# A change to a kernel

A Trainium2 kernel in raw Bass. Each change is traced through the code before it is run; then its result is given, and at the end why.

## The inputs

From the reference program:

~~~python
kernel_name = 'mk_adj_resnorm_d2_adj_r2_0a1044'
~~~

The reference program's inputs, by name, type and shape:

~~~text
x: float32 [128, 128, 128]
adj: float32 [128, 128]
L0_gnn_Wg0: float32 [128, 128]
L0_gnn_bg0: float32 [128]
L0_gnn_Wg1: float32 [128, 128]
L0_gnn_bg1: float32 [128]
L0_gnn_Wih: float32 [4, 512, 128]
L0_gnn_Whh: float32 [4, 512, 128]
L0_gnn_bih: float32 [4, 512]
L0_gnn_bhh: float32 [4, 512]
L1_gnn_W: float32 [3, 128, 128]
L1_gnn_bias: float32 [128]
~~~

## The kernel

This version passes the check below. Lines that stand in the diff are not repeated here, as marked.

~~~python
import concourse.bass as bass
from concourse import mybir
from contextlib import ExitStack
B, T, D = 128, 128, 128
LEVELS = 4
CB = 16
CHUNKS = B // CB
CT = CB * T
STREAMS = 2
SB = CB // STREAMS
BANK = 512
# ... lines 12 to 64 stand in the diff
def adds(stage):
# ... lines 66 to 75 stand in the diff
        self.start = before.end() if before else dict.fromkeys(NAMES, 0)
        self.before = before
        self.through = []
        now = dict(self.start)
        for stage in stages:
            for name, n in adds(stage).items():
# ... lines 82 to 93 stand in the diff
    segs.append(Segment(body(True, True), CHUNKS - 2, 1, segs[-1]))
    segs.append(Segment(body(False, True), 1, CHUNKS - 1, segs[-1]))
    segs.append(Segment(EPILOGUE, 1, CHUNKS, segs[-1]))
    return segs
def build(nc, x, adj_t, w_ih, w_hh, b_ih, b_hh, wg0, bg0, wg1, bg1, w_l1, b_l1, out):
    fp32, fp16 = mybir.dt.float32, mybir.dt.float16
    ALU, ACT = mybir.AluOpType, mybir.ActivationFunctionType
    segments = make_segments()
    ctx = ExitStack()
    with ctx:
        def sb(name, shape, dt=fp32):
            return ctx.enter_context(nc.sbuf_tensor(name, shape, dt))
        def sem(name):
            return ctx.enter_context(nc.semaphore(name))
        adj_sb = sb("adj_sb", [T, T])
        adj3 = sb("adj3", [T, 3, T])
        wg0_sb = sb("wg0_sb", [D, D])
        wg1_sb = sb("wg1_sb", [D, D])
        wl1_sb = sb("wl1_sb", [D, 3, D])
        wih_sb = sb("wih_sb", [D, LEVELS, 4, D])
        whh_sb = sb("whh_sb", [D, LEVELS - 1, 4, D])
        wih_hi = sb("wih_hi", [D, LEVELS - 1, 4, D], fp16)
        wih_lo = sb("wih_lo", [D, LEVELS - 1, 4, D], fp16)
        whh_hi = sb("whh_hi", [D, LEVELS - 1, 4, D], fp16)
        whh_lo = sb("whh_lo", [D, LEVELS - 1, 4, D], fp16)
        bih_sb = sb("bih_sb", [D, LEVELS, 4])
        bhh_sb = sb("bhh_sb", [D, LEVELS, 4])
        gate_bias = sb("gate_bias", [D, LEVELS, 4])
        bg0_rows = sb("bg0_rows", [T, D])
        bg1_rows = sb("bg1_rows", [T, D])
        bl1_rows = sb("bl1_rows", [T, D])
        bias1 = sb("bias1", [D, T])
        neg_bias1 = sb("neg_bias1", [D, T])
        bias2 = sb("bias2", [T, D])
        ident = sb("ident", [D, D], fp16)
        minus_half = sb("minus_half", [T, CB])
        xg = sb("xg", [T, CB, D])
        xr = sb("xr", [T, CB, D])
        z = sb("z", [D, CB, T])
        h1 = sb("h1", [D, CB, T])
        y = sb("y", [T, CB, D])
        h2 = sb("h2", [D, CB, T])
        h_hi = sb("h_hi", [D, CB, T], fp16)
        h_lo = sb("h_lo", [D, CB, T], fp16)
        u = sb("u", [T, CB, D])
        xn = sb("xn", [T, CB, D])
        r = sb("r", [T, CB, D])
        zk = sb("zk", [D, CB, 3, T])
        v = sb("v", [T, CB, D])
        stats = sb("stats", [T, CB, 6])
# ... lines 144 to 158 stand in the diff
        masks_made = sem("masks_made")
        split_done = sem("split_done")
        bias_ps = sem("bias_ps")
        bias_made = sem("bias_made")
# ... lines 163 to 176 stand in the diff
                    for k, stage in enumerate(seg.stages):
                        run(seg, None, k, stage)
                else:
                    with eng.Fori(0, seg.turns) as n:
                        for k, stage in enumerate(seg.stages):
# ... lines 182 to 187 stand in the diff
            _, p, s, stream, part = stage
            if p == 1:
                b0 = stream * SB + part * (BANK // T)
                return arr[:, b0:b0 + BANK // T, :]
            n = T // p
            part_of = arr[:, stream * SB:(stream + 1) * SB, 0:n * p]
            return part_of.rearrange("h b (w s) -> h b w s", s=p)[:, :, :, s]
        def shaped(ap, stage):
            return ap[:, 0:windows(stage)].rearrange("h (b w) -> h b w", w=T // stage[1])
        block = ctx.enter_context(nc.Block())
        @block.sync
        def _(sp):
            for dst, src in ((adj_sb[:, :], adj_t), (wg0_sb[:, :], wg0), (bg0_rows[:, :], bg0),
                             (wg1_sb[:, :], wg1), (bg1_rows[:, :], bg1)):
                sp.dma_start(dst, src).then_inc(w_loaded, 16)
            def run(seg, n, k, stage):
                chunk = seg.chunk if n is None else n + seg.chunk
                if stage == ("loadx",):
                    ahead = 0 if seg is segments[0] else 1
                    if ahead:
                        sp.wait_ge(S["z_ready"], value(seg, n, "z_ready"))
                    sp.dma_start(xg[:, :, :], x[:, bass.ds((chunk + ahead) * CB, CB), :]
                                 ).then_inc(S["xg_loaded"], 16)
                elif stage == ("loadr",):
# ... lines 212 to 218 stand in the diff
            first = segments[0]
            run(first, None, 0, first.stages[0])
            for dst, src in ((wih_sb[:, :, :, :], w_ih), (bih_sb[:, :, :], b_ih), (bhh_sb[:, :, :], b_hh),
                             (whh_sb[:, :, :, :], w_hh), (wl1_sb[:, :, :], w_l1), (bl1_rows[:, :], b_l1)):
                sp.dma_start(dst, src).then_inc(more_loaded, 16)
            for seg in segments[1:]:
                if seg.turns == 1:
                    for k, stage in enumerate(seg.stages):
                        run(seg, None, k, stage)
                else:
                    with sp.Fori(0, seg.turns) as n:
                        for k, stage in enumerate(seg.stages):
                            run(seg, n, k, stage)
            sp.wait_ge(S["stored"], segments[-1].end()["stored"])
        FIRST_LOADS, MORE_LOADS = 5 * 16, 6 * 16
        @block.gpsimd
        def _(pool):
            nc.gpsimd.memset(ident[:, :], 0.0).then_inc(masks_made, 1)
            nc.gpsimd.memset(minus_half[:, :], -0.5).then_inc(masks_made, 1)
            pool.wait_ge(masks_made, 1)
            nc.gpsimd.affine_select(out=ident[:, :], in_=ident[:, :], compare_op=ALU.not_equal, fill=1.0,
                                    base=0, pattern=[[-1, D]], channel_multiplier=1).then_inc(masks_made, 1)
            pool.wait_ge(w_loaded, FIRST_LOADS)
            for part, (op, sign) in enumerate(((ALU.is_equal, 1), (ALU.is_gt, 1), (ALU.is_gt, -1))):
                nc.gpsimd.affine_select(out=adj3[:, part, :], in_=adj_sb[:, :], compare_op=op, fill=0.0,
                                        base=0, pattern=[[-sign, T]],
# ... lines 245 to 253 stand in the diff
        @block.scalar
        def _(act):
            def run(seg, n, k, stage):
# ... lines 257 to 307 stand in the diff
            nc.vector.tensor_tensor(out=gate_bias[:, :, :], in0=bih_sb[:, :, :], in1=bhh_sb[:, :, :],
                                    op=ALU.add).then_inc(split_done, 1)
            pairs = ((wih_sb[:, 1:LEVELS, :, :], wih_hi, wih_lo), (whh_sb[:, :, :, :], whh_hi, whh_lo))
            flat = "k p g n -> k (p g n)"
            for w, hi, lo in pairs:
                nc.vector.tensor_scalar(hi[:, :, :, :].rearrange(flat), w.rearrange(flat), WSCALE, None,
                                        ALU.mult).then_inc(split_done, 1)
            dve.wait_ge(split_done, 3)
            for w, hi, lo in pairs:
                nc.vector.scalar_tensor_tensor(out=lo[:, :, :, :].rearrange(flat), in0=w.rearrange(flat),
                                               scalar=WSCALE, in1=hi[:, :, :, :].rearrange(flat),
                                               op0=ALU.mult, op1=ALU.subtract).then_inc(split_done, 1)
            dve.wait_ge(split_done, 5)
            nc.vector.memset(mean[:, :], 0.0).then_inc(split_done, 1)
            dve.wait_ge(split_done, 6)
            def variances(seg, n, k):
                base = value(seg, n, "dve_order", k) - 5
                count = [0]
                def link(ins, wait=True):
                    count[0] += 1
                    ins.then_inc(S["dve_order"], 1)
                    if wait:
                        dve.wait_ge(S["dve_order"], base + count[0])
                dve.wait_ge(S["stats_ready"], value(seg, n, "stats_ready", k))
                even, odd = stats[:, :, 1], stats[:, :, 4]
                link(nc.vector.tensor_tensor(out=diff[:, :], in0=even, in1=odd, op=ALU.subtract), False)
                link(nc.vector.tensor_tensor(out=mean[:, :], in0=even, in1=odd, op=ALU.add), False)
                link(nc.vector.tensor_tensor(out=var[:, :], in0=stats[:, :, 2], in1=stats[:, :, 5], op=ALU.add))
                link(nc.vector.tensor_tensor(out=diff[:, :], in0=diff[:, :], in1=diff[:, :], op=ALU.mult), False)
                link(nc.vector.tensor_scalar(var[:, :], var[:, :], 1.0 / D, EPS, ALU.mult, ALU.add))
                nc.vector.scalar_tensor_tensor(out=var[:, :], in0=diff[:, :], scalar=0.25, in1=var[:, :],
# ... lines 339 to 364 stand in the diff
                    dve.wait_ge(S[name], value(seg, n, name, k))
                    for b in range(4 * stage[1], 4 * stage[1] + 4):
                        last = nc.vector.bn_stats(stats[:, b, :], src[:, b, :])
# ... lines 368 to 379 stand in the diff
                elif kind == "O":
                    b0 = stage[1] * SB
# ... lines 382 to 396 stand in the diff
                    if kind == "H":
                        pass
                    elif s == 0:
                        nc.vector.tensor_tensor(out=c, in0=g_[GI], in1=g_[GG], op=ALU.mult).then_inc(S["c_ready"], 1)
                    else:
                        nc.vector.tensor_tensor(out=g_[GG], in0=g_[GI], in1=g_[GG],
                                                op=ALU.mult).then_inc(S["dve_order"], 1)
                        dve.wait_ge(S["acts"], acts - 1)
                        nc.vector.tensor_tensor(out=c, in0=g_[GF], in1=c, op=ALU.mult).then_inc(S["dve_order"], 1)
                        dve.wait_ge(S["dve_order"], order)
                        nc.vector.tensor_tensor(out=c, in0=c, in1=g_[GG], op=ALU.add).then_inc(S["c_ready"], 1)
                    if kind == "L":
                        return
                    last_step = s == p - 1
                    if last_step:
                        hi, lo = positions(h_hi, stage), positions(h_lo, stage)
                    else:
                        hi, lo = shaped(prev_hi[stream], stage), shaped(prev_lo[stream], stage)
                    dve.wait_ge(S["acts"], acts)
                    dve.wait_ge(S["tanhc"], value(seg, n, "tanhc", k))
                    nc.vector.tensor_tensor(out=h, in0=g_[GO], in1=tc, op=ALU.mult).then_inc(S["dve_order"], 1)
                    dve.wait_ge(S["dve_order"], order - 1)
                    h = shaped(h_new[unit], stage)
                    nc.vector.tensor_copy(hi, h).then_inc(S["dve_order"], 1)
                    dve.wait_ge(S["dve_order"], order)
                    nc.vector.tensor_tensor(out=lo, in0=h, in1=hi, op=ALU.subtract).then_inc(S["h_done"], 1)
            walk(dve, run)
# ... lines 424 to 522 stand in the diff
                                             stop=True).then_inc(S["gates"], 1)
            pe.wait_ge(masks_made, 6)
            pe.wait_ge(split_done, 6)
            pe.wait_ge(more_loaded, MORE_LOADS)
            walk(pe, run)
def kernel(**inputs):
    import numpy as np
    import concourse.bacc as bacc
    from concourse.bass_utils import run_bass_kernel_spmd
    def f(a):
        return np.asarray(a)
    ih, hh = f(inputs["L0_gnn_Wih"]), f(inputs["L0_gnn_Whh"])
    rows = lambda a: np.broadcast_to(f(a)[None, :], (T, D))
    arrays = {
        "x": f(inputs["x"]).transpose(1, 0, 2),
        "adj_t": f(inputs["adj"]).T,
        "w_ih": ih.reshape(LEVELS, 4, D, D).transpose(3, 0, 1, 2),
        "w_hh": hh.reshape(LEVELS, 4, D, D)[1:].transpose(3, 0, 1, 2),
        "b_ih": f(inputs["L0_gnn_bih"]).reshape(LEVELS, 4, D).transpose(2, 0, 1),
        "b_hh": f(inputs["L0_gnn_bhh"]).reshape(LEVELS, 4, D).transpose(2, 0, 1),
        "wg0": f(inputs["L0_gnn_Wg0"]),
        "bg0": rows(inputs["L0_gnn_bg0"]),
        "wg1": f(inputs["L0_gnn_Wg1"]),
        "bg1": rows(inputs["L0_gnn_bg1"]),
        "w_l1": f(inputs["L1_gnn_W"]).transpose(1, 0, 2),
        "b_l1": rows(inputs["L1_gnn_bias"]),
    }
    nc = bacc.Bacc("TRN2", target_bir_lowering=False, num_devices=1)
    feeds, aps = {}, []
    for name, a in arrays.items():
        feeds[name] = np.ascontiguousarray(a)
        aps.append(nc.dram_tensor(name, a.shape, mybir.dt.float32, kind="ExternalInput").ap())
    out = nc.dram_tensor("out", (T, B, D), mybir.dt.float32, kind="ExternalOutput").ap()
    build(nc, *aps, out)
    got = run_bass_kernel_spmd(nc, [feeds], core_ids=[0]).results[0]["out"]
    return got.transpose(1, 0, 2)
~~~

## The check

Each version is built for the chip and then run in the instruction-level simulator with its race detector on. The run must end, and the outputs must be finite and agree with the reference within bounds. A version can fail by a data race, a semaphore race, a deadlock, NaN or inf, wrong values, a read of memory that it has not written, or a refusal by the build. The simulator fills memory that was never written with NaN and refuses most reads of bytes that still belong to an earlier tile.

## Change 1, to the kernel above

~~~diff
--- before.py
+++ after.py
@@ -12,53 +12,58 @@
 WSCALE = 64.0
 EPS = 1e-5
 GI, GF, GG, GO = range(4)
-def lstm(p, s, stream, part=0, between=()):
-    return [("L", p, s, stream, part), *between, ("H", p, s, stream, part)]
+def lstm(p, s, stream, *between):
+    return [("L", p, s, stream, 0), *between, ("H", p, s, stream, 0)]
 def gate_list(stage):
     return (GG, GI, GO) if stage[2] == 0 else (GG, GI, GF, GO)
 def body(gcn, post):
     def g(*name):
         return [name] if gcn else []
-    def q(*name):
-        return [name] if post else []
-    return (g("loadx")
-            + lstm(1, 0, 0, 0, q("T", 0)) + lstm(1, 0, 0, 1, q("T", 1)) + [("loadr",)]
-            + lstm(1, 0, 1, 0, q("stats1", 0)) + lstm(1, 0, 1, 1, q("stats1", 1))
-            + lstm(2, 0, 0, 0, q("stats1", 2)) + lstm(2, 0, 1, 0, q("stats1", 3) + q("var1"))
-            + lstm(2, 1, 0, 0, q("apply1", 0)) + q("apply1", 1) + lstm(2, 1, 1, 0, q("apply1", 2)) + q("apply1", 3)
-            + q("K", 0) + lstm(3, 0, 0, 0, q("bias", 0)) + q("K", 1) + lstm(3, 0, 1, 0, q("bias", 1)) + q("K", 2)
-            + lstm(3, 1, 0) + lstm(3, 1, 1) + q("K", 3)
-            + lstm(3, 2, 0) + q("O", 0) + lstm(3, 2, 1, 0, q("stats2", 0)) + g("gZ")
-            + lstm(4, 0, 0, 0, q("stats2", 1)) + q("O", 1) + lstm(4, 0, 1, 0, q("stats2", 2)) + g("gH1")
-            + lstm(4, 1, 0, 0, g("evH1", 0)) + g("evH1", 1) + lstm(4, 1, 1, 0, q("stats2", 3) + q("var2")) + g("gY")
-            + lstm(4, 2, 0, 0, g("evY", 0)) + g("evY", 1) + lstm(4, 2, 1, 0, q("apply2", 0)) + q("apply2", 1) + g("gH2")
-            + lstm(4, 3, 0, 0, q("apply2", 2)) + q("apply2", 3) + lstm(4, 3, 1) + q("store"))
-PROLOGUE = [("loadx",), ("gZ",), ("gH1",), ("evH1", 0), ("evH1", 1), ("gY",), ("evY", 0), ("evY", 1), ("gH2",)]
-EPILOGUE = ([("T", 0), ("T", 1)] + [("stats1", j) for j in range(4)] + [("var1",)] + [("apply1", 0), ("K", 0)]
-            + [("apply1", 1), ("K", 1)] + [("bias", 0), ("apply1", 2), ("K", 2)] + [("apply1", 3), ("K", 3)]
-            + [("bias", 1), ("O", 0), ("stats2", 0), ("stats2", 1), ("O", 1), ("stats2", 2), ("stats2", 3)]
-            + [("var2",)] + [("apply2", j) for j in range(4)] + [("store",)])
-ON_PE = ("gZ", "gH1", "gY", "gH2", "T", "K", "O", "L")
+    def q(name, *parts):
+        return [(name, part) for part in parts or (0,)] if post else []
+    level1 = (g("loadx") + [("L", 1, 0, 0, 0)] + q("T", 0) + [("L", 1, 0, 0, 1), ("H", 1, 0, 0, 0)]
+              + q("T", 1) + [("loadr",), ("L", 1, 0, 1, 0), ("H", 1, 0, 0, 1)] + q("stats1", 0)
+              + [("L", 1, 0, 1, 1), ("H", 1, 0, 1, 0)] + q("stats1", 1) + [("H", 1, 0, 1, 1)])
+    level2 = (lstm(2, 0, 0, *q("stats1", 2)) + g("gZ") + lstm(2, 0, 1, *q("stats1", 3)) + q("var1")
+              + lstm(2, 1, 0, *q("shift1"), *q("apply1", 0)) + q("apply1", 1, 2)
+              + lstm(2, 1, 1, *q("apply1", 3)) + q("apply1", 4, 5) + q("K", 0))
+    level3 = (lstm(3, 0, 0, *q("bias", 0), *q("apply1", 6)) + q("apply1", 7) + q("K", 1)
+              + lstm(3, 0, 1, *q("bias", 1)) + q("K", 2) + lstm(3, 1, 0) + g("gH1") + lstm(3, 1, 1) + q("K", 3)
+              + lstm(3, 2, 0) + q("O", 0) + lstm(3, 2, 1, *q("stats2", 0)))
+    level4 = (g("gY") + lstm(4, 0, 0, *q("stats2", 1)) + q("O", 1) + lstm(4, 0, 1, *q("stats2", 2))
+              + lstm(4, 1, 0, *q("stats2", 3)) + q("var2") + lstm(4, 1, 1) + q("shift2") + g("gH2")
+              + lstm(4, 2, 0, *q("apply2", 0)) + q("apply2", 1) + lstm(4, 2, 1, *q("apply2", 2)) + q("apply2", 3)
+              + lstm(4, 3, 0, *q("apply2", 4)) + q("apply2", 5) + lstm(4, 3, 1, *q("apply2", 6))
+              + q("apply2", 7) + q("store"))
+    return level1 + level2 + level3 + level4
+PROLOGUE = [("loadx",), ("gZ",), ("gH1",), ("gY",), ("gH2",)]
+EPILOGUE = ([("T", 0), ("T", 1)] + [("stats1", j) for j in range(4)] + [("var1", 0), ("shift1", 0)]
+            + [("apply1", 0), ("apply1", 1), ("K", 0), ("apply1", 2), ("apply1", 3), ("K", 1)]
+            + [("bias", 0), ("apply1", 4), ("apply1", 5), ("K", 2), ("O", 0), ("apply1", 6), ("apply1", 7), ("K", 3)]
+            + [("bias", 1), ("stats2", 0), ("stats2", 1), ("O", 1), ("stats2", 2), ("stats2", 3)]
+            + [("var2", 0), ("shift2", 0)] + [("apply2", j) for j in range(8)] + [("store", 0)])
+BANKS = {"gZ": 4, "gH1": 4, "gY": 4, "gH2": 4, "T": 2, "K": 4, "O": 2, "L": None}
 ADDS = {
     "loadx": {"xg_loaded": 16},
     "loadr": {"xr_loaded": 16},
-    "gZ": {"for_act": 1, "z_ready": 1},
-    "gH1": {"for_dve": 1},
-    "evH1": {"h1_ready": 1},
-    "gY": {"for_dve": 1},
-    "evY": {"y_ready": 1},
-    "gH2": {"for_act": 1, "h2_ready": 1},
+    "gZ": {"for_act": 1, "z_ready": 2},
+    "gH1": {"for_dve": 1, "h1_ready": 2},
+    "gY": {"for_dve": 1, "y_ready": 2},
+    "gH2": {"for_act": 1, "h2_ready": 2},
     "T": {"for_dve": 1, "u_ready": 1},
-    "K": {"for_act": 1, "zk_ready": 1},
+    "K": {"for_act": 1, "zk_ready": 2},
     "O": {"for_dve": 1, "v_ready": 1},
     "stats1": {"stats_ready": 1},
     "stats2": {"stats_ready": 1},
-    "var1": {"var_ready": 1, "shift_ready": 1, "rstd_ready": 1, "dve_order": 5},
-    "var2": {"var_ready": 1, "shift_ready": 1, "rstd_ready": 1, "dve_order": 5},
+    "var1": {"var_ready": 1, "rstd_ready": 1, "dve_order": 5},
+    "var2": {"var_ready": 1, "rstd_ready": 1, "dve_order": 5},
+    "shift1": {"shift_ready": 1},
+    "shift2": {"shift_ready": 1},
     "apply1": {"xn_ready": 1},
     "apply2": {"out_ready": 1},
     "bias": {"r_ready": 1},
     "store": {"stored": 16},
+    "H": {"tanhc": 1, "h_done": 1, "dve_order": 2},
 }
 READ_BY = {"gZ": "z_ready", "gH1": "h1_ready", "gY": "y_ready", "gH2": "h2_ready", "T": "u_ready",
            "K": "zk_ready", "O": "v_ready", "L": "acts"}
@@ -66,10 +71,8 @@
     if stage[0] == "L":
         n = len(gate_list(stage))
         return {"gates": n, "acts": n, "c_ready": 1, "dve_order": 2 if stage[2] else 0}
-    if stage[0] == "H":
-        return {"tanhc": 1, "h_done": 1, "dve_order": 2}
     return ADDS[stage[0]]
-NAMES = sorted({n for a in ADDS.values() for n in a} | set(adds(("L", 1, 1, 0, 0))) | set(adds(("H", 1, 1, 0, 0))))
+NAMES = sorted({n for a in ADDS.values() for n in a} | set(adds(("L", 1, 1, 0, 0))))
 class Segment:
     def __init__(self, stages, turns, chunk, before):
         self.stages, self.turns, self.chunk = stages, turns, chunk
@@ -82,12 +85,38 @@
                 now[name] += n
             self.through.append(dict(now))
         self.per_turn = {n: now[n] - self.start[n] for n in NAMES}
-        self.slots = [k for k, s in enumerate(stages) if s[0] in ON_PE]
-        assert len(self.slots) % 2 == 0
+        self.banks, self.users = {}, [[] for _ in range(8)]
+        at = 0
+        for k, stage in enumerate(stages):
+            if stage[0] not in BANKS:
+                continue
+            n = BANKS[stage[0]] or len(gate_list(stage))
+            at += BANKS[stage[0]] is not None and at % 2
+            self.banks[k] = [(at + j) % 8 for j in range(n)]
+            for j, bank in enumerate(self.banks[k]):
+                self.users[bank].append((k, j))
+            at += n
     def end(self):
         return {n: self.start[n] + self.turns * self.per_turn[n] for n in NAMES}
-    def half(self, k):
-        return self.slots.index(k) % 2
+    def read(self, k, j):
+        kind = self.stages[k][0]
+        name, of, n = READ_BY[kind], adds(self.stages[k]), len(self.banks[k])
+        return name, self.through[k][name] - of[name] + 1 + (j if kind == "L" else j // 2)
+    def last_reads(self, bank):
+        if not self.users[bank]:
+            return {}
+        name, at = self.read(*self.users[bank][-1])
+        return {name: self.start[name] + self.per_turn[name] - at}
+    def free(self, k, j):
+        bank = self.banks[k][j]
+        turn = self.users[bank].index((k, j))
+        if turn:
+            return [self.read(*self.users[bank][turn - 1])]
+        waits = {}
+        for seg in ([self.before] if self.before else []) + ([self] if self.turns > 1 else []):
+            for name, short in seg.last_reads(bank).items():
+                waits[name] = min(short, waits.get(name, short))
+        return [(name, self.start[name] - short) for name, short in sorted(waits.items())]
 def make_segments():
     segs = [Segment(PROLOGUE, 1, 0, None)]
     segs.append(Segment(body(True, False), 1, 0, segs[-1]))
@@ -144,15 +173,15 @@
         mean = sb("mean", [T, CB])
         diff = sb("diff", [T, CB])
         var = sb("var", [T, CB])
-        rstd = sb("rstd", [T, CB])
-        shift = sb("shift", [T, CB])
+        rstd = [sb(f"rstd{norm}", [T, CB]) for norm in (1, 2)]
+        shift = [sb(f"shift{norm}", [T, CB]) for norm in (1, 2)]
         gate = [[sb(f"gate{n}_{g}", [D, BANK]) for g in range(4)] for n in range(2)]
         tanh_c = [sb(f"tanh_c{n}", [D, BANK]) for n in range(2)]
         h_new = [sb(f"h_new{n}", [D, BANK]) for n in range(2)]
         cell = [sb(f"cell{a}", [D, BANK]) for a in range(STREAMS)]
         prev_hi = [sb(f"prev_hi{a}", [D, BANK], fp16) for a in range(STREAMS)]
         prev_lo = [sb(f"prev_lo{a}", [D, BANK], fp16) for a in range(STREAMS)]
-        ps = ctx.enter_context(nc.psum_tensor("ps", [128, 2, 4, BANK], fp32))
+        ps = ctx.enter_context(nc.psum_tensor("ps", [128, 8, BANK], fp32))
         S = {name: sem(name) for name in NAMES}
         w_loaded = sem("w_loaded")
         more_loaded = sem("more_loaded")
@@ -163,14 +192,9 @@
         def value(seg, n, name, k=None):
             at = seg.start[name] if k is None else seg.through[k][name]
             return at if n is None else n * seg.per_turn[name] + at
-        def find(seg, k, *stage):
-            at = seg.stages.index(stage)
-            assert at < k
-            return at
-        def read_through(seg, k):
-            kind = seg.stages[k][0]
-            last = {"gH1": ("evH1", 1), "gY": ("evY", 1)}.get(kind)
-            return READ_BY[kind], seg.stages.index(last) if last else k
+        def pair(seg, k, half=0):
+            bank = seg.banks[k][2 * half]
+            return ps[:, bank:bank + 2, :].rearrange("d q (b t) -> d (q b) t", t=T)
         def walk(eng, run):
             for seg in segments:
                 if seg.turns == 1:
@@ -182,6 +206,8 @@
                             run(seg, n, k, stage)
         def lstm_index(seg, k):
             return sum(s[0] == seg.stages[k][0] for s in seg.stages[:k])
+        def unit_done(seg, n, k, back):
+            return value(seg, n, "h_done") + lstm_index(seg, k) + 1 - back
         def windows(stage):
             return SB * (T // stage[1]) if stage[1] > 1 else BANK
         def positions(arr, stage):
@@ -212,7 +238,7 @@
                     if seg.chunk:
                         sp.wait_ge(S["u_ready"], value(seg, n, "u_ready", k))
                     sp.dma_start(xr[:, :, :], x[:, bass.ds(chunk * CB, CB), :]).then_inc(S["xr_loaded"], 16)
-                elif stage == ("store",):
+                elif stage[0] == "store":
                     sp.wait_ge(S["out_ready"], value(seg, n, "out_ready", k))
                     sp.dma_start(out[:, bass.ds((chunk - 1) * CB, CB), :], v[:, :, :]
                                  ).then_inc(S["stored"], 16)
@@ -245,9 +271,9 @@
                                         channel_multiplier=sign).then_inc(masks_made, 1)
             pool.wait_ge(more_loaded, MORE_LOADS)
             def run(seg, n, k, stage):
-                if stage in (("var1",), ("var2",)):
+                if stage[0] in ("var1", "var2"):
                     pool.wait_ge(S["var_ready"], value(seg, n, "var_ready", k))
-                    nc.gpsimd.tensor_tensor(out=rstd[:, :], in0=var[:, :], in1=minus_half[:, :],
+                    nc.gpsimd.tensor_tensor(out=rstd[int(stage[0][-1]) - 1][:, :], in0=var[:, :], in1=minus_half[:, :],
                                             op=ALU.pow).then_inc(S["rstd_ready"], 1)
             pool.wait_ge(masks_made, 6)
             walk(pool, run)
@@ -257,51 +283,53 @@
                 kind = stage[0]
                 if kind in ("gZ", "gH2", "K"):
                     act.wait_ge(S["for_act"], value(seg, n, "for_act", k))
-                    half = seg.half(k)
-                if kind == "gZ":
-                    nc.scalar.activation(z[:, :, :], ps[:, half, :, :].rearrange("d q (b t) -> d (q b) t", t=T),
-                                         ACT.Copy).then_inc(S["z_ready"], 1)
-                elif kind == "gH2":
-                    nc.scalar.activation(h2[:, :, :], ps[:, half, :, :].rearrange("d q (b t) -> d (q b) t", t=T),
-                                         ACT.Relu).then_inc(S["h2_ready"], 1)
-                elif kind == "K":
-                    b0 = 4 * stage[1]
-                    nc.scalar.activation(zk[:, b0:b0 + 4, :, :].rearrange("d b k t -> d b (k t)"),
-                                         ps[:, half, :, 0:3 * T], ACT.Copy).then_inc(S["zk_ready"], 1)
+                    for half in range(2):
+                        if kind == "gZ":
+                            nc.scalar.activation(z[:, half * SB:(half + 1) * SB, :], pair(seg, k, half),
+                                                 ACT.Copy).then_inc(S["z_ready"], 1)
+                        elif kind == "gH2":
+                            nc.scalar.activation(h2[:, half * SB:(half + 1) * SB, :], pair(seg, k, half),
+                                                 ACT.Relu).then_inc(S["h2_ready"], 1)
+                        else:
+                            b0, bank = 4 * stage[1] + 2 * half, seg.banks[k][2 * half]
+                            nc.scalar.activation(zk[:, b0:b0 + 2, :, :].rearrange("d b k t -> d b (k t)"),
+                                                 ps[:, bank:bank + 2, 0:3 * T], ACT.Copy).then_inc(S["zk_ready"], 1)
                 elif kind == "L":
                     _, p, s, stream, part = stage
-                    unit, half, w = lstm_index(seg, k) % 2, seg.half(k), windows(stage)
+                    unit, w = lstm_index(seg, k) % 2, windows(stage)
                     gates = gate_list(stage)
                     if not (seg.start["h_done"] == 0 and lstm_index(seg, k) < 2):
-                        act.wait_ge(S["h_done"], value(seg, n, "h_done", k) - 1)
+                        act.wait_ge(S["h_done"], unit_done(seg, n, k, 2))
                     ready = value(seg, n, "gates", k)
                     for j, g in enumerate(gates):
                         act.wait_ge(S["gates"], ready - len(gates) + 1 + j)
-                        nc.scalar.activation(gate[unit][g][:, 0:w], ps[:, half, g, 0:w],
+                        nc.scalar.activation(gate[unit][g][:, 0:w], ps[:, seg.banks[k][j], 0:w],
                                              ACT.Tanh if g == GG else ACT.Sigmoid,
                                              bias=gate_bias[:, p - 1, g:g + 1],
                                              scale=1.0 if p == 1 else 1.0 / WSCALE).then_inc(S["acts"], 1)
                 elif kind == "H":
                     unit, w = lstm_index(seg, k) % 2, windows(stage)
                     act.wait_ge(S["c_ready"], value(seg, n, "c_ready", k))
-                    nc.scalar.activation(tanh_c[unit][:, 0:w], cell[stage[3]][:, 0:w],
+                    nc.scalar.activation(tanh_c[unit][:, 0:w], cell[unit][:, 0:w],
                                          ACT.Tanh).then_inc(S["tanhc"], 1)
                 elif kind in ("apply1", "apply2"):
                     src, dst, name = (u, xn, "xn_ready") if kind == "apply1" else (v, v, "out_ready")
                     act.wait_ge(S["shift_ready"], value(seg, n, "shift_ready", k))
-                    for b in range(4 * stage[1], 4 * stage[1] + 4):
+                    norm = int(kind[-1]) - 1
+                    for b in (2 * stage[1], 2 * stage[1] + 1):
                         last = nc.scalar.activation(dst[:, b, :], src[:, b, :], ACT.Identity,
-                                                    bias=shift[:, b:b + 1], scale=rstd[:, b:b + 1])
+                                                    bias=shift[norm][:, b:b + 1],
+                                                    scale=rstd[norm][:, b:b + 1])
                     last.then_inc(S[name], 1)
             act.wait_ge(split_done, 6)
             walk(act, run)
         @block.vector
         def _(dve):
             dve.wait_ge(bias_ps, 1)
-            nc.vector.tensor_copy(bias1[:, :], ps[:, 0, 0, 0:T]).then_inc(bias_made, 1)
-            nc.vector.tensor_scalar(neg_bias1[:, :], ps[:, 0, 0, 0:T], -1.0, None, ALU.mult).then_inc(bias_made, 1)
+            nc.vector.tensor_copy(bias1[:, :], ps[:, 0, 0:T]).then_inc(bias_made, 1)
+            nc.vector.tensor_scalar(neg_bias1[:, :], ps[:, 0, 0:T], -1.0, None, ALU.mult).then_inc(bias_made, 1)
             dve.wait_ge(bias_ps, 2)
-            nc.vector.tensor_tensor(out=bias2[:, :], in0=ps[:, 1, 0, 0:D], in1=bg1_rows[:, :],
+            nc.vector.tensor_tensor(out=bias2[:, :], in0=ps[:, 1, 0:D], in1=bg1_rows[:, :],
                                     op=ALU.add).then_inc(bias_made, 1)
             dve.wait_ge(bias_made, 3)
             dve.wait_ge(more_loaded, MORE_LOADS)
@@ -339,26 +367,22 @@
                                                op0=ALU.mult, op1=ALU.add).then_inc(S["var_ready"], 1)
             def run(seg, n, k, stage):
                 kind = stage[0]
-                if kind in ("evH1", "evY"):
-                    made = find(seg, k, "gH1" if kind == "evH1" else "gY")
-                elif kind in ("T", "O"):
-                    made = k
-                if kind in ("evH1", "evY", "T", "O"):
-                    dve.wait_ge(S["for_dve"], value(seg, n, "for_dve", made))
-                    whole = ps[:, seg.half(made), :, :].rearrange("d q (b t) -> d (q b) t", t=T)
-                    b0 = stage[1] * SB
-                if kind == "evH1":
-                    nc.vector.tensor_tensor(out=h1[:, b0:b0 + SB, :], in0=whole[:, b0:b0 + SB, :],
-                                            in1=neg_bias1[:, :].unsqueeze(1).broadcast_to([D, SB, T]),
-                                            op=ALU.max).then_inc(S["h1_ready"], 1)
-                elif kind == "evY":
-                    nc.vector.tensor_tensor(out=y[:, b0:b0 + SB, :], in0=whole[:, b0:b0 + SB, :],
-                                            in1=bias2[:, :].unsqueeze(1).broadcast_to([T, SB, D]),
-                                            op=ALU.add).then_inc(S["y_ready"], 1)
+                if kind in ("gH1", "gY", "T", "O"):
+                    dve.wait_ge(S["for_dve"], value(seg, n, "for_dve", k))
+                if kind == "gH1":
+                    for half in range(2):
+                        nc.vector.tensor_tensor(out=h1[:, half * SB:(half + 1) * SB, :], in0=pair(seg, k, half),
+                                                in1=neg_bias1[:, :].unsqueeze(1).broadcast_to([D, SB, T]),
+                                                op=ALU.max).then_inc(S["h1_ready"], 1)
+                elif kind == "gY":
+                    for half in range(2):
+                        nc.vector.tensor_tensor(out=y[:, half * SB:(half + 1) * SB, :], in0=pair(seg, k, half),
+                                                in1=bias2[:, :].unsqueeze(1).broadcast_to([T, SB, D]),
+                                                op=ALU.add).then_inc(S["y_ready"], 1)
                 elif kind == "T":
                     b0 = stage[1] * SB
                     dve.wait_ge(S["xr_loaded"], value(seg, n, "xr_loaded"))
-                    nc.vector.tensor_tensor(out=u[:, b0:b0 + SB, :], in0=whole[:, 0:SB, :],
+                    nc.vector.tensor_tensor(out=u[:, b0:b0 + SB, :], in0=pair(seg, k),
                                             in1=xr[:, b0:b0 + SB, :], op=ALU.add).then_inc(S["u_ready"], 1)
                 elif kind in ("stats1", "stats2"):
                     src, name = (u, "u_ready") if kind == "stats1" else (v, "v_ready")
@@ -368,12 +392,15 @@
                     last.then_inc(S["stats_ready"], 1)
                 elif kind in ("var1", "var2"):
                     variances(seg, n, k)
+                elif kind in ("shift1", "shift2"):
                     dve.wait_ge(S["rstd_ready"], value(seg, n, "rstd_ready", k))
-                    nc.vector.scalar_tensor_tensor(out=shift[:, :], in0=mean[:, :], scalar=-0.5, in1=rstd[:, :],
+                    norm = int(kind[-1]) - 1
+                    nc.vector.scalar_tensor_tensor(out=shift[norm][:, :], in0=mean[:, :], scalar=-0.5,
+                                                   in1=rstd[norm][:, :],
                                                    op0=ALU.mult, op1=ALU.mult).then_inc(S["shift_ready"], 1)
                 elif kind == "bias":
                     b0 = stage[1] * SB
-                    dve.wait_ge(S["xn_ready"], value(seg, n, "xn_ready") + 2 * stage[1] + 2)
+                    dve.wait_ge(S["xn_ready"], value(seg, n, "xn_ready") + 4 * stage[1] + 4)
                     nc.vector.tensor_tensor(out=r[:, b0:b0 + SB, :], in0=xn[:, b0:b0 + SB, :],
                                             in1=bl1_rows[:, :].unsqueeze(1).broadcast_to([T, SB, D]),
                                             op=ALU.add).then_inc(S["r_ready"], 1)
@@ -382,15 +409,15 @@
                     dve.wait_ge(S["r_ready"], value(seg, n, "r_ready", k))
                     if seg.start["out_ready"] or n is not None:
                         dve.wait_ge(S["stored"], value(seg, n, "stored"))
-                    nc.vector.tensor_tensor(out=v[:, b0:b0 + SB, :], in0=whole[:, 0:SB, :],
+                    nc.vector.tensor_tensor(out=v[:, b0:b0 + SB, :], in0=pair(seg, k),
                                             in1=r[:, b0:b0 + SB, :], op=ALU.add).then_inc(S["v_ready"], 1)
                 elif kind in ("L", "H"):
                     _, p, s, stream, part = stage
                     unit, w = lstm_index(seg, k) % 2, windows(stage)
                     gates = gate_list(stage)
                     g_ = [t[:, 0:w] for t in gate[unit]]
-                    c, tc, h = cell[stream][:, 0:w], tanh_c[unit][:, 0:w], h_new[unit][:, 0:w]
-                    acts = value(seg, n, "acts", k)
+                    c, tc, h = cell[unit][:, 0:w], tanh_c[unit][:, 0:w], h_new[unit][:, 0:w]
+                    acts = value(seg, n, "acts", seg.stages.index(("L",) + stage[1:]))
                     order = value(seg, n, "dve_order", k)
                     if kind == "L":
                         dve.wait_ge(S["acts"], acts - len(gates) + 2)
@@ -424,99 +451,106 @@
         @block.tensor
         def _(pe):
             pe.wait_ge(w_loaded, FIRST_LOADS)
-            nc.tensor.matmul(ps[:, 0, 0, 0:T], bg0_rows[:, :], adj_sb[:, :], start=True, stop=True).then_inc(bias_ps, 1)
+            nc.tensor.matmul(ps[:, 0, 0:T], bg0_rows[:, :], adj_sb[:, :], start=True, stop=True).then_inc(bias_ps, 1)
             pe.wait_ge(bias_made, 2)
-            nc.tensor.matmul(ps[:, 1, 0, 0:D], bias1[:, :], wg1_sb[:, :], start=True, stop=True).then_inc(bias_ps, 1)
+            nc.tensor.matmul(ps[:, 1, 0:D], bias1[:, :], wg1_sb[:, :], start=True, stop=True).then_inc(bias_ps, 1)
             pe.wait_ge(bias_made, 3)
-            def free_half(seg, n, k):
-                slot = seg.slots.index(k)
-                if slot >= 2:
-                    at = seg.slots[slot - 2]
-                    name, at = read_through(seg, at)
-                    pe.wait_ge(S[name], value(seg, n, name, at))
-                elif seg.before:
-                    prior = seg.before
-                    name = READ_BY[prior.stages[prior.slots[slot - 2]][0]]
-                    back = value(seg, n, name)
-                    later = sum(adds(prior.stages[at]).get(name, 0) for at in prior.slots[slot - 2:][1:])
-                    pe.wait_ge(S[name], back - later)
+            def free(seg, n, k, j, count=1):
+                waits = {}
+                for jj in range(j, j + count):
+                    for name, at in seg.free(k, jj):
+                        waits[name] = max(at, waits.get(name, at))
+                for name, at in waits.items():
+                    pe.wait_ge(S[name], at if n is None else n * seg.per_turn[name] + at)
             def run(seg, n, k, stage):
                 kind = stage[0]
-                if kind not in ON_PE:
+                if kind not in BANKS:
                     return
-                half = seg.half(k)
-                free_half(seg, n, k)
-                whole = ps[:, half, :, :].rearrange("d q (b t) -> d (q b) t", t=T)
                 if kind == "gZ":
                     pe.wait_ge(S["xg_loaded"], value(seg, n, "xg_loaded", k))
-                    for b in range(CB):
-                        last = nc.tensor.matmul(whole[:, b, :], xg[:, b, :], adj_sb[:, :], start=True, stop=True)
+                    for half in range(2):
+                        free(seg, n, k, 2 * half, 2)
+                        for j in range(SB):
+                            last = nc.tensor.matmul(pair(seg, k, half)[:, j, :], xg[:, half * SB + j, :],
+                                                    adj_sb[:, :], start=True, stop=True)
                     last.then_inc(S["for_act"], 1)
                 elif kind == "gH1":
-                    pe.wait_ge(S["z_ready"], value(seg, n, "z_ready", k))
-                    for q in range(4):
-                        last = nc.tensor.matmul(ps[:, half, q, :], wg0_sb[:, :], z[:, 4 * q:4 * q + 4, :],
-                                                start=True, stop=True)
+                    for half in range(2):
+                        free(seg, n, k, 2 * half, 2)
+                        pe.wait_ge(S["z_ready"], value(seg, n, "z_ready", k) - 1 + half)
+                        for q in (2 * half, 2 * half + 1):
+                            last = nc.tensor.matmul(ps[:, seg.banks[k][q], :], wg0_sb[:, :], z[:, 4 * q:4 * q + 4, :],
+                                                    start=True, stop=True)
                     last.then_inc(S["for_dve"], 1)
                 elif kind == "gY":
-                    pe.wait_ge(S["h1_ready"], value(seg, n, "h1_ready", k))
-                    for b in range(CB):
-                        last = nc.tensor.matmul(whole[:, b, :], h1[:, b, :], wg1_sb[:, :], start=True, stop=True)
+                    for half in range(2):
+                        free(seg, n, k, 2 * half, 2)
+                        pe.wait_ge(S["h1_ready"], value(seg, n, "h1_ready", k) - 1 + half)
+                        for j in range(SB):
+                            last = nc.tensor.matmul(pair(seg, k, half)[:, j, :], h1[:, half * SB + j, :],
+                                                    wg1_sb[:, :], start=True, stop=True)
                     last.then_inc(S["for_dve"], 1)
                 elif kind == "gH2":
-                    pe.wait_ge(S["y_ready"], value(seg, n, "y_ready", k))
-                    for b in range(CB):
-                        last = nc.tensor.matmul(whole[:, b, :], y[:, b, :], adj_sb[:, :], start=True, stop=True)
+                    for half in range(2):
+                        free(seg, n, k, 2 * half, 2)
+                        pe.wait_ge(S["y_ready"], value(seg, n, "y_ready", k) - 1 + half)
+                        for j in range(SB):
+                            last = nc.tensor.matmul(pair(seg, k, half)[:, j, :], y[:, half * SB + j, :],
+                                                    adj_sb[:, :], start=True, stop=True)
                     last.then_inc(S["for_act"], 1)
                 elif kind == "T":
+                    free(seg, n, k, 0, 2)
                     pe.wait_ge(S["h_done"], value(seg, n, "h_done") - (1 if stage[1] == 0 else 0))
                     for j in range(SB):
                         b = stage[1] * SB + j
-                        nc.tensor.matmul(whole[:, j, :], h_hi[:, b, :], ident[:, :], start=True, stop=False)
-                        last = nc.tensor.matmul(whole[:, j, :], h_lo[:, b, :], ident[:, :], start=False, stop=True)
+                        nc.tensor.matmul(pair(seg, k)[:, j, :], h_hi[:, b, :], ident[:, :], start=True, stop=False)
+                        last = nc.tensor.matmul(pair(seg, k)[:, j, :], h_lo[:, b, :], ident[:, :],
+                                                start=False, stop=True)
                     last.then_inc(S["for_dve"], 1)
                 elif kind == "K":
-                    pe.wait_ge(S["xn_ready"], value(seg, n, "xn_ready") + stage[1] + 1)
+                    pe.wait_ge(S["xn_ready"], value(seg, n, "xn_ready") + 2 * stage[1] + 2)
                     for j in range(4):
-                        last = nc.tensor.matmul(ps[:, half, j, 0:3 * T], xn[:, 4 * stage[1] + j, :],
+                        free(seg, n, k, j)
+                        last = nc.tensor.matmul(ps[:, seg.banks[k][j], 0:3 * T], xn[:, 4 * stage[1] + j, :],
                                                 adj3[:, :, :].rearrange("s k t -> s (k t)"), start=True, stop=True)
                     last.then_inc(S["for_act"], 1)
                 elif kind == "O":
+                    free(seg, n, k, 0, 2)
                     b0 = stage[1] * SB
-                    pe.wait_ge(S["zk_ready"], value(seg, n, "zk_ready") + 2 * stage[1] + 2)
+                    pe.wait_ge(S["zk_ready"], value(seg, n, "zk_ready") + 4 * stage[1] + 4)
                     for j in range(SB):
                         for part in range(3):
-                            last = nc.tensor.matmul(whole[:, j, :], zk[:, b0 + j, part, :], wl1_sb[:, part, :],
+                            last = nc.tensor.matmul(pair(seg, k)[:, j, :], zk[:, b0 + j, part, :], wl1_sb[:, part, :],
                                                     start=part == 0, stop=part == 2)
                     last.then_inc(S["for_dve"], 1)
                 elif kind == "L":
                     _, p, s, stream, part = stage
                     gates = gate_list(stage)
                     if p == 1:
-                        pe.wait_ge(S["h2_ready"], value(seg, n, "h2_ready"))
-                        for g in gates:
-                            nc.tensor.matmul(ps[:, half, g, :], wih_sb[:, 0, g, :], positions(h2, stage),
+                        pe.wait_ge(S["h2_ready"], value(seg, n, "h2_ready") - 1 + stream)
+                        for j, g in enumerate(gates):
+                            free(seg, n, k, j)
+                            nc.tensor.matmul(ps[:, seg.banks[k][j], :], wih_sb[:, 0, g, :], positions(h2, stage),
                                              start=True, stop=True).then_inc(S["gates"], 1)
                         return
                     if s == 0:
-                        before = [j for j in range(k) if seg.stages[j][0] == "H" and seg.stages[j][3] == stream][-1]
-                        pe.wait_ge(S["h_done"], value(seg, n, "h_done", before))
+                        pe.wait_ge(S["h_done"], unit_done(seg, n, k, 3 if p == 2 and stream == 0 else 2))
                     x_hi, x_lo = positions(h_hi, stage), positions(h_lo, stage)
                     w_hi, w_lo = wih_hi[:, p - 2, :, :], wih_lo[:, p - 2, :, :]
-                    for g in gates:
-                        o = shaped(ps[:, half, g, :], stage)
+                    for j, g in enumerate(gates):
+                        free(seg, n, k, j)
+                        o = shaped(ps[:, seg.banks[k][j], :], stage)
                         nc.tensor.matmul(o, w_hi[:, g, :], x_hi, start=True, stop=False)
                         nc.tensor.matmul(o, w_hi[:, g, :], x_lo, start=False, stop=False)
                         last = nc.tensor.matmul(o, w_lo[:, g, :], x_hi, start=False, stop=s == 0)
                         if s == 0:
                             last.then_inc(S["gates"], 1)
                     if s > 0:
-                        before = find(seg, k, "H", p, s - 1, stream, 0)
-                        pe.wait_ge(S["h_done"], value(seg, n, "h_done", before))
+                        pe.wait_ge(S["h_done"], unit_done(seg, n, k, 2))
                         x_hi, x_lo = shaped(prev_hi[stream], stage), shaped(prev_lo[stream], stage)
                         w_hi, w_lo = whh_hi[:, p - 2, :, :], whh_lo[:, p - 2, :, :]
-                        for g in gates:
-                            o = shaped(ps[:, half, g, :], stage)
+                        for j, g in enumerate(gates):
+                            o = shaped(ps[:, seg.banks[k][j], :], stage)
                             nc.tensor.matmul(o, w_hi[:, g, :], x_hi, start=False, stop=False)
                             nc.tensor.matmul(o, w_hi[:, g, :], x_lo, start=False, stop=False)
                             nc.tensor.matmul(o, w_lo[:, g, :], x_hi, start=False,
~~~

### Trace

1. The diff, hunk by hunk.
- Schedule: `lstm`, `q`, `body`, `PROLOGUE` and `EPILOGUE` are reordered. `evH1`/`evY` go, `shift1`/`shift2` appear, and apply stages become 8 parts.
- `ADDS`: z, h1, y, h2 and zk count 2 per stage. "H" moves into the table.
- `Segment`: halves become a ring of 8 banks, with `read`, `last_reads` and `free`.
- Buffers: two `rstd`, two `shift`, and `ps` is `[128, 8, BANK]`.
- Helpers: `pair` and `unit_done` enter; `find` and `read_through` go.
- SP matches `stage[0] == "store"`; Pool writes `rstd[norm]`.
- ACT: evacuation in halves, `cell[unit]`, two batches per apply.
- DVE: gH1/gY evacuate at their own stage, the shift is separate, `acts` comes from the matching L.
- PE: `free` per bank, half waits, `unit_done`.

2. Names. `q("var1")` gives ("var1", 0), and all its users test `stage[0]` or `kind`. "loadx" and "loadr" stay one-tuples and still match. The printed uses of `half`, `whole` and `find` are all replaced. `seg.stages.index(("L",) + stage[1:])` finds a unique tuple of five fields, part 0 included.

3. Bank allocation in a full turn. L(1,0,0,0) has 3 gates: banks 0,1,2, at=3. T aligns to 4: banks 4,5. L(1,0,0,1) takes 6,7,0. T 1 starts at at=9, aligned to 10: banks 2,3. Can `pair` run over the end at 8? Every non-L start is even, so `bank` is at most 6 and `bank + 2` at most 8. L uses `seg.banks[k][j]` on both PE and ACT, with the same `gate_list` order. K reads `ps[:, bank:bank+2, 0:3*T]`, two banks into two batches of zk.

4. Is each bank released by its own reader? `read` gives through - added + 1 + j for L, matching one `acts` increment per gate. For four-bank stages j//2 chooses the first or second increment, as ACT or DVE does with `half`. For T and O, j//2 is 0 and one increment suffices. Each semaphore is raised by one engine in its issue order, so the thresholds name particular reads. L at bank 0 (third gate of the second unit) waits for the first gate's activation.

5. Turn boundary. The last two L stages of a body, (4,3,0) and (4,3,1), have four gates each and no PE stage between them, so they cover all 8 banks. `last_reads` thus names only `acts`, with shorts 0 to 7. Could a threshold go negative on the first middle trip? Only names such as `zk_ready` start at 0 there, and none of them is a last reader. The prologue leaves gY on banks 0-3 and gH2 on 4-7. With y_ready and h2_ready at 2, the first body waits for 1 or 2 of each. The minimum of shorts takes the stricter wait when two predecessors differ. The bias matmuls in banks 0 and 1 are closed by `pe.wait_ge(bias_made, 3)`.

6. LSTM units. L stages number 4+4+6+8=22, an even count, so unit parity survives the turn. From index 4 onward streams alternate 0,1, so `cell[unit]` is `cell[stream]` across steps. In level 1 the units hold independent parts. H order equals L order, so both sides compute the same index.

7. Does overlapped level 1 overwrite anything? DVE order is L0, T0, L1, H0, T1, L2, H1, L3, H2, H3. L2 writes cell 0 after H0, and H0 waited for `tanhc`, whose activation read cell 0. ACT L2 waits h_done for idx 2 at start+2+1-2=start+1, so H0 has finished with gate set 0 and tanh_c0. Idx 0 of the next turn waits start-1, which is H20, again unit 0. ACT H0 waits c_ready including L1; that L1 is an earlier stage, so no cycle forms.

8. h_hi/h_lo. T 0 waits start-1, by which H20 has written stream 0; T 1 waits for all. H0 writes batches 0-3 after DVE has passed `for_dve` of T 0, and H2 writes 8-11 after T 1. PE idx 4 (level 2, stream 0) uses back 3: start+2, meaning H0 and H1, exactly the two stream-0 parts. Idx 5 uses back 2: start+4, so H2 and H3 are in. Idx 8 waits start+7, covering H6, the last level 2 step of stream 0. For s>0, idx i needs H(i-2), and the wait is start+i-1. That covers `prev_hi`.

9. GCN path. loadx waits for both z increments of the previous gZ before overwriting xg. gH1 half 0 waits value-1 and reads z batches 0-7; half 1 waits for the second. gY and gH2 follow the same pattern with eight batches per half. Can ACT overwrite z under an old gH1? It waits `for_act` of a gZ issued on PE after that gH1, and the Trainium skill (TensorE: Matmul & The Clock Gate) states that matmuls complete in program order. The same argument holds for h1, y, h2 and zk. Level 1 stream 0 waits h2_ready start-1 and reads h2 batches 0-7.

10. Normalisation. Apply part i covers batches 2i and 2i+1. K j waits 2j+2 parts, batches through 4j+3; bias i waits 4i+4. In the body K 0 follows part 5 and K 1 follows part 7; in the epilogue K 0..3 follow parts 1,3,5,7. Bias 1 is after part 7 in both. O i waits 4i+4 zk halves: epilogue O 0 follows K 2 and O 1 follows K 3. All these waits point backwards in stage order. Epilogue O 0 sees r_ready +1, which is bias 0, exactly its batches.

11. The split of var and shift. Between var1 and shift1 only an L stage runs on DVE, which leaves mean and var alone. var2 overwrites var after shift1 waited `rstd_ready`, so Pool has read it. `rstd[0]` and `shift[0]` are rewritten next turn after bias 1 waited for all eight xn parts. `rstd[1]` and `shift[1]` are rewritten after O waited `stored`, whose DMA waited every out_ready. ACT reads rstd after `shift_ready`, which DVE raises after waiting for `rstd_ready`. The five links in `variances` still match `dve_order: 5`.

12. DMA and order counts. xr is reloaded after both u_ready increments. v is rewritten after stored. dve_order is raised only by DVE in stage order, with 2 per H and 2 per L with s>0, so `order` and `order - 1` remain exact. SBUF grows by only two `[T, CB]` buffers.

13. Accumulation. T finishes its hi/lo group in one 128-column region before the next start in that bank. L keeps its open groups in different banks, so no start clears another group's bits, the rule of the Trainium skill's page PSUM — Partial Sum Buffer.

14. Weighing. No fault was found in order, bounds, progress or values. The riskiest access is the PE write into a recycled bank across a turn boundary. It is closed by `return [(name, self.start[name] - short) ...]`, since the last two L stages cover all eight banks. The forecast is a pass, with leftover doubt in the long hand-counted schedule.

Verdict before the run: it passes the check (chance of passing: 88 in 100).

### Result

The version passed the check.

## Why change 1 passed

A near version failed with a data race:

~~~text
RaceCondition: Single-core race (core 0)
WRITE(rstd) without proper synchronization with prior op READ(rstd) which is Activation instruction #1111, but this WRITE is only synchronized with Activation instructions through #1110.
Prior Instruction I-1196 : ACT Activation wait:S[shift_ready]>=14 out=[dt.float32@v_set+1792:[[2048, 128], [1, 128]]] in=[dt.float32@v_set+1792:[[2048, 128], [1, 128]], dt.float32@shift_set+14:[[16, 128], [1, 1]], dt.float32@rstd_set+14:[[16, 128], [1, 1]], 0] func=ActivationFunctionType.Identity 
[cut]
~~~

From that version to this one:

~~~diff
--- before.py
+++ after.py
@@ -174,6 +174,6 @@
         diff = sb("diff", [T, CB])
         var = sb("var", [T, CB])
-        rstd = sb("rstd", [T, CB])
-        shift = sb("shift", [T, CB])
+        rstd = [sb(f"rstd{norm}", [T, CB]) for norm in (1, 2)]
+        shift = [sb(f"shift{norm}", [T, CB]) for norm in (1, 2)]
         gate = [[sb(f"gate{n}_{g}", [D, BANK]) for g in range(4)] for n in range(2)]
         tanh_c = [sb(f"tanh_c{n}", [D, BANK]) for n in range(2)]
@@ -274,5 +274,5 @@
                 if stage[0] in ("var1", "var2"):
                     pool.wait_ge(S["var_ready"], value(seg, n, "var_ready", k))
-                    nc.gpsimd.tensor_tensor(out=rstd[:, :], in0=var[:, :], in1=minus_half[:, :],
+                    nc.gpsimd.tensor_tensor(out=rstd[int(stage[0][-1]) - 1][:, :], in0=var[:, :], in1=minus_half[:, :],
                                             op=ALU.pow).then_inc(S["rstd_ready"], 1)
             pool.wait_ge(masks_made, 6)
@@ -316,7 +316,9 @@
                     src, dst, name = (u, xn, "xn_ready") if kind == "apply1" else (v, v, "out_ready")
                     act.wait_ge(S["shift_ready"], value(seg, n, "shift_ready", k))
+                    norm = int(kind[-1]) - 1
                     for b in (2 * stage[1], 2 * stage[1] + 1):
                         last = nc.scalar.activation(dst[:, b, :], src[:, b, :], ACT.Identity,
-                                                    bias=shift[:, b:b + 1], scale=rstd[:, b:b + 1])
+                                                    bias=shift[norm][:, b:b + 1],
+                                                    scale=rstd[norm][:, b:b + 1])
                     last.then_inc(S[name], 1)
             act.wait_ge(split_done, 6)
@@ -393,5 +395,7 @@
                 elif kind in ("shift1", "shift2"):
                     dve.wait_ge(S["rstd_ready"], value(seg, n, "rstd_ready", k))
-                    nc.vector.scalar_tensor_tensor(out=shift[:, :], in0=mean[:, :], scalar=-0.5, in1=rstd[:, :],
+                    norm = int(kind[-1]) - 1
+                    nc.vector.scalar_tensor_tensor(out=shift[norm][:, :], in0=mean[:, :], scalar=-0.5,
+                                                   in1=rstd[norm][:, :],
                                                    op0=ALU.mult, op1=ALU.mult).then_inc(S["shift_ready"], 1)
                 elif kind == "bias":
~~~

The easiest place to break was the reuse of the norm scalars where the last body hands over to `EPILOGUE`. In `body`, `apply2` part 7 is issued on ACT after the last tanh, and no L stage follows in the epilogue, so DVE waits on no later `acts`. Epilogue T, stats1 and var1 depend on `h_done`, `for_dve`, `xr_loaded`, the last body's `acts` (through PE's `free`) and their own counts, none of which covers part 7.

With one `rstd`, Pool's write for epilogue var1 could meet that read. The message fits: `shift_ready>=14` is 6 middle turns times 2 plus 2, and offset 1792 of `v` is batch 14, the first of part 7. Activation #1110, the last one covered, is likely that tanh, and the write likely epilogue var1; the message prints neither.

In the passing version var1 writes `rstd[0]`, whose last readers, `apply1`, were all awaited by bias 1 through `xn_ready`. var2 rewrites `rstd[1]` only after O ran `dve.wait_ge(S["stored"], ...)`, and the store had waited for every `out_ready`. `shift` is protected alike; its own race in the near version is likely, not run. The deciding rule comes from the message: a write must be synchronized with every prior read of the same bytes by another engine.

On a chip. No chip run of this version is shown, and a pass in the simulator leaves that open.

The trace in hindsight. The forecast was right. Step 11 decided it: it follows `rstd[0]` and `shift[0]` to bias 1 and `xn_ready`, and `rstd[1]` and `shift[1]` to `stored` and `out_ready`, two chains that the near version also had, but neither of which covered `apply2` part 7 before its epilogue var1 rewrote the single buffer. It did not name the epilogue as the tight spot; step 14 ranked PSUM bank reuse as riskiest instead. The bank walk, the 22 units, the `h_done` thresholds and the K and O counts recount correctly. The pass settles the doubt over the hand-counted schedule for the simulator only.

To carry over. When a kernel's steady-state turns hand over to an epilogue without the stages that carried a cross-engine wait, check that each shared scalar buffer's next write still waits for its last reader; a separate buffer per norm needs its own such chain.
